# Reordering of the attention pipeline slot on ScalarE, VectorE and TensorE: high halves, mixed-low copies, turns and output pieces

A Trainium2 kernel in raw Bass, reviewed for correctness before it was run.

## The reference

~~~python
import numpy as np
import jax
import jax.numpy as jnp
def _softmax(x, axis=-1):
    return jax.nn.softmax(x, axis=axis)
def _gelu(x):
    return jax.nn.gelu(x, approximate=True)
def _silu(x):
    return jax.nn.silu(x)
def _sigmoid(x):
    return jax.nn.sigmoid(x)
def _layernorm(x, axis=-1, eps=1e-05):
    m = jnp.mean(x, axis=axis, keepdims=True)
    v = jnp.var(x, axis=axis, keepdims=True)
    return (x - m) / jnp.sqrt(v + eps)
def _scatter_add(tgt, idx, src, axis=0):
    return tgt.at[idx].add(src)
def _segment_sum(src, seg, n):
    return jax.ops.segment_sum(src, seg, n)
kernel_name = 'mk_seq_postln_d1_jaxref_r4_bf6818'
def setup_inputs(seed: int=0):
    np.random.seed(seed)
    _w = jnp.asarray
    def _L0_attn_setup():
        import jax, jax.numpy as jnp
        import numpy as np
        DIM = 256
        HEADS = 16
        HEAD_DIM = DIM // HEADS
        SCALE = HEAD_DIM ** (-0.5)
        def apply_rope(x, theta=10000.0):
            n, d = (x.shape[2], x.shape[3])
            seq = jnp.arange(n, dtype=jnp.float32)
            inv = 1.0 / theta ** (jnp.arange(0, d, 2, dtype=jnp.float32) / d)
            freqs = seq[:, None] * inv[None, :]
            cos = jnp.cos(freqs)[None, None]
            sin = jnp.sin(freqs)[None, None]
            x1, x2 = jnp.split(x, 2, axis=-1)
            return jnp.concatenate([x1 * cos - x2 * sin, x1 * sin + x2 * cos], axis=-1)
        key = jax.random.key(seed)
        ks = jax.random.split(key, 7)
        s = DIM ** (-0.5)
        return {'x': jax.random.normal(ks[0], (2, 512, DIM), dtype=jnp.float32), 'Wqkv': jax.random.normal(ks[1], (3 * DIM, DIM), dtype=jnp.float32) * s, 'bqkv': jax.random.normal(ks[2], (3 * DIM,), dtype=jnp.float32) * 0.02, 'Wpre': jax.random.normal(ks[3], (HEADS, HEADS), dtype=jnp.float32) * HEADS ** (-0.5), 'Wpost': jax.random.normal(ks[4], (HEADS, HEADS), dtype=jnp.float32) * HEADS ** (-0.5), 'Wout': jax.random.normal(ks[5], (DIM, DIM), dtype=jnp.float32) * s, 'bout': jax.random.normal(ks[6], (DIM,), dtype=jnp.float32) * 0.02}
    _L0_attn_in = _L0_attn_setup()
    def _L0_ffn_setup():
        import jax, jax.numpy as jnp
        import numpy as np
        LN_EPS = 1e-05
        NORM_EPS = 1e-12
        def _layernorm(x, gamma, beta):
            mu = x.mean(axis=-1, keepdims=True)
            var = ((x - mu) ** 2).mean(axis=-1, keepdims=True)
            return (x - mu) * jax.lax.rsqrt(var + LN_EPS) * gamma + beta
        def _l2norm(x, axis):
            n = jnp.sqrt((x ** 2).sum(axis=axis, keepdims=True))
            return x / jnp.maximum(n, NORM_EPS)
        key = jax.random.key(seed)
        ks = jax.random.split(key, 4)
        B, N, D, E, S, H = (64, 64, 256, 16, 16, 64)
        x = jax.random.normal(ks[0], (B, N, D), dtype=jnp.float32)
        mu = jax.random.normal(ks[1], (D, E, S), dtype=jnp.float32) / np.sqrt(D)
        w1 = jax.random.normal(ks[2], (E, D, H), dtype=jnp.float32) * np.sqrt(2.0 / D)
        w2 = jax.random.normal(ks[3], (E, H, D), dtype=jnp.float32) * np.sqrt(2.0 / (H + D))
        return {'x': x, 'ln_gamma': jnp.ones((D,), jnp.float32), 'ln_beta': jnp.zeros((D,), jnp.float32), 'mu': mu, 'scale': jnp.ones((1,), jnp.float32), 'w1': w1, 'b1': jnp.zeros((E, H), jnp.float32), 'w2': w2, 'b2': jnp.zeros((E, D), jnp.float32)}
    _L0_ffn_in = _L0_ffn_setup()
    _d = {'L0_attn_x': _L0_attn_in['x'], 'L0_attn_Wqkv': _L0_attn_in['Wqkv'], 'L0_attn_bqkv': _L0_attn_in['bqkv'], 'L0_attn_Wpre': _L0_attn_in['Wpre'], 'L0_attn_Wpost': _L0_attn_in['Wpost'], 'L0_attn_Wout': _L0_attn_in['Wout'], 'L0_attn_bout': _L0_attn_in['bout'], 'L0_ffn_ln_gamma': _L0_ffn_in['ln_gamma'], 'L0_ffn_ln_beta': _L0_ffn_in['ln_beta'], 'L0_ffn_mu': _L0_ffn_in['mu'], 'L0_ffn_scale': _L0_ffn_in['scale'], 'L0_ffn_w1': _L0_ffn_in['w1'], 'L0_ffn_b1': _L0_ffn_in['b1'], 'L0_ffn_w2': _L0_ffn_in['w2'], 'L0_ffn_b2': _L0_ffn_in['b2']}
    _x0 = _d['L0_attn_x']
    _d['L0_attn_x'] = jax.random.normal(jax.random.fold_in(jax.random.key(seed), 1), (4, 2048, 256), dtype=_x0.dtype)
    del _x0
    return _d
def reference(L0_attn_x, L0_attn_Wqkv, L0_attn_bqkv, L0_attn_Wpre, L0_attn_Wpost, L0_attn_Wout, L0_attn_bout, L0_ffn_ln_gamma, L0_ffn_ln_beta, L0_ffn_mu, L0_ffn_scale, L0_ffn_w1, L0_ffn_b1, L0_ffn_w2, L0_ffn_b2):
    def _L0_attn_ref(x, Wqkv, bqkv, Wpre, Wpost, Wout, bout):
        import jax, jax.numpy as jnp
        import numpy as np
        DIM = 256
        HEADS = 16
        HEAD_DIM = DIM // HEADS
        SCALE = HEAD_DIM ** (-0.5)
        def apply_rope(x, theta=10000.0):
            n, d = (x.shape[2], x.shape[3])
            seq = jnp.arange(n, dtype=jnp.float32)
            inv = 1.0 / theta ** (jnp.arange(0, d, 2, dtype=jnp.float32) / d)
            freqs = seq[:, None] * inv[None, :]
            cos = jnp.cos(freqs)[None, None]
            sin = jnp.sin(freqs)[None, None]
            x1, x2 = jnp.split(x, 2, axis=-1)
            return jnp.concatenate([x1 * cos - x2 * sin, x1 * sin + x2 * cos], axis=-1)
        b, n, _ = x.shape
        qkv = x @ Wqkv.T + bqkv
        q, k, v = jnp.split(qkv, 3, axis=-1)
        reshape = lambda t: t.reshape(b, n, HEADS, HEAD_DIM).transpose(0, 2, 1, 3)
        q, k, v = (reshape(q), reshape(k), reshape(v))
        q = apply_rope(q)
        k = apply_rope(k)
        logits = jnp.einsum('bhid,bhjd->bhij', q, k) * SCALE
        logits = jnp.einsum('bhij,gh->bgij', logits, Wpre)
        attn = jax.nn.softmax(logits, axis=-1)
        attn = jnp.einsum('bhij,gh->bgij', attn, Wpost)
        out = jnp.einsum('bhij,bhjd->bhid', attn, v)
        out = out.transpose(0, 2, 1, 3).reshape(b, n, DIM)
        return out @ Wout.T + bout
    def _L0_ffn_ref(x, ln_gamma, ln_beta, mu, scale, w1, b1, w2, b2):
        import jax, jax.numpy as jnp
        import numpy as np
        LN_EPS = 1e-05
        NORM_EPS = 1e-12
        def _layernorm(x, gamma, beta):
            mu = x.mean(axis=-1, keepdims=True)
            var = ((x - mu) ** 2).mean(axis=-1, keepdims=True)
            return (x - mu) * jax.lax.rsqrt(var + LN_EPS) * gamma + beta
        def _l2norm(x, axis):
            n = jnp.sqrt((x ** 2).sum(axis=axis, keepdims=True))
            return x / jnp.maximum(n, NORM_EPS)
        B, N, D = x.shape
        _, E, S = mu.shape
        xn = _layernorm(x, ln_gamma, ln_beta)
        x_unit = _l2norm(xn, axis=-1)
        mu_unit = _l2norm(mu, axis=0)
        logits = jnp.einsum('bnd,des->bnes', x_unit * scale, mu_unit)
        dispatch = jax.nn.softmax(logits, axis=1)
        combine = jax.nn.softmax(logits.reshape(B, N, E * S), axis=-1).reshape(B, N, E, S)
        slot_in = jnp.einsum('bnd,bnes->besd', xn, dispatch)
        h = jax.nn.gelu(jnp.einsum('besd,edh->besh', slot_in, w1) + b1[None, :, None, :], approximate=False)
        slot_out = jnp.einsum('besh,ehd->besd', h, w2) + b2[None, :, None, :]
        out = jnp.einsum('besd,bnes->bnd', slot_out, combine)
        return out
    x = L0_attn_x
    x = _layernorm(x + _L0_attn_ref(x, L0_attn_Wqkv, L0_attn_bqkv, L0_attn_Wpre, L0_attn_Wpost, L0_attn_Wout, L0_attn_bout), axis=-1)
    x = _layernorm(x + _L0_ffn_ref(x, L0_ffn_ln_gamma, L0_ffn_ln_beta, L0_ffn_mu, L0_ffn_scale, L0_ffn_w1, L0_ffn_b1, L0_ffn_w2, L0_ffn_b2), axis=-1)
    return x
_drawn_inputs = setup_inputs
def setup_inputs(seed=0):
    import zlib
    import numpy as np
    out = dict(_drawn_inputs(seed))
    spreads = {'L0_ffn_ln_gamma': (1.0, 0.6),
     'L0_ffn_ln_beta': (0.0, 0.726),
     'L0_ffn_b1': (0.0, 0.8),
     'L0_ffn_b2': (0.0, 0.318)}
    factors = {'L0_attn_bqkv': 3.563,
     'L0_attn_bout': 2.7,
     'L0_ffn_mu': 8.0,
     'L0_ffn_w1': 4.74,
     'L0_ffn_w2': 3.887}
    for name, (base, spread) in spreads.items():
        noise = np.random.default_rng([zlib.crc32(name.encode()), seed]).standard_normal(out[name].shape)
        drawn = base * np.exp(spread * noise) if base else spread * noise
        out[name] = jnp.asarray(drawn.astype(out[name].dtype))
    for name, factor in factors.items():
        out[name] = (out[name] * factor).astype(out[name].dtype)
    return out
~~~

## The kernel before

This version passed the check below.

Parts that the change does not touch are left out, as marked.

~~~python
from contextlib import ExitStack
import math
import concourse.bass as bass
from concourse import mybir
import numpy as np
F32 = mybir.dt.float32
F32R = mybir.dt.float32r
F16 = mybir.dt.float16
I32 = mybir.dt.int32
ALU = mybir.AluOpType
ACT = mybir.ActivationFunctionType
X = mybir.AxisListType.X
P = 128
B, N, DIM = 4, 2048, 256
H, HD = 16, 16
HALF = HD // 2
KT = DIM // P
QI = P // H
HQ = QI // 2
HP = P // 2
TI = 16
NIT = N // (TI * QI)
TG = 8
GI = TG * QI
JT = N // P
NC = 4
CW = N // NC
JC = JT // NC
JH = JT // 2
LC = 3
NL = LC * CW
N2 = N // 2
GQ = H // 4
E, S, HID = 16, 16, 64
ES = E * S
EP = E // 2
PSCALE = 1024.0
LIFT = 14
RLIFT = 24
MDROP = PSCALE * 2.0 ** -RLIFT
ASCALE, KSCALE = 256.0, 16.0
SSCALE = 1.0 / (ASCALE * KSCALE)
LN_EPS = 1e-5
NORM_EPS2 = 1e-24
MAGIC = 1597463007.0
LOW = -3.0e38
NEWTON = 3
PE_SLOT = dict(y=3, turn_u=11, logits=12, turn_c=15)
ACT_SLOT = dict(turn_u=11, weigh=13, turn_c=15)
DVE_SLOT = dict(residual=4, stats=4, seed1=5, centre=6, norm1=8, norm2=8, squares=8, seed2=9,
                keep=12, weigh=13, combine=14)
POOL_SLOT = dict(bias=1, root1=6, root2=10)
def seq_layer(nc, x, xT, wqk, wv, bqk, bv, wpre, wpost, imask, wout, bout, gamma, beta, mu, scale,
              w1, b1, w2, b2, cos_t, sin_t, ident_d, out):
    ctx = ExitStack()
    with ctx:
        def sb(name, shape, dt=F32):
            return ctx.enter_context(nc.sbuf_tensor(name, shape, dt))
        def sem(name):
            return ctx.enter_context(nc.semaphore(name))
        d_x1 = nc.dram_tensor("d_x1", (B, NIT, P, DIM), F32).ap()
        d_xn = nc.dram_tensor("d_xn", (B, NIT, P, DIM), F32).ap()
        d_lg = nc.dram_tensor("d_lg", (B, NIT, P, ES), F32).ap()
        d_ct = nc.dram_tensor("d_ct", (B, NIT, P, KT, P), F32).ap()
        big = sb("big", [P, JT * H * GI])
        PT = big[:, :].bitcast(F16).rearrange("p (j g s i) -> p j g s i", j=JT, g=H, s=2)
        KH = sb("KH", [P, KT, N], F16)
        KL = sb("KL", [P, KT, N], F16)
        V = sb("V", [P, JT, H, 2, HD], F16)
        Q = sb("Q", [P, KT, N])
        AH = sb("AH", [P, TG, KT, P], F16)
        AL = sb("AL", [P, TG, KT, P], F16)
# ... lines 73 to 143 left out
        XN = part(JT * (DIM + 1)).rearrange("p (r d) -> p r d", r=JT)
        LG = part(JT * ES).rearrange("p (r e) -> p r e", r=JT)
        CT = part(JT * ES).rearrange("p (r e) -> p r e", r=JT)
        MB = part(ES)
# ... lines 148 to 150 left out
        SO = part(KT * DIM).rearrange("p (k d) -> p k d", k=KT)
        HB = part(EP * S).rearrange("p (a s) -> p a s", a=EP)
# ... lines 153 to 159 left out
        psS = ctx.enter_context(nc.psum_tensor("psS", [P, NC, CW], F32))
        psP = ctx.enter_context(nc.psum_tensor("psP", [P, 2, CW], F32))
        psO = ctx.enter_context(nc.psum_tensor("psO", [P, CW], F32))
        psM = ctx.enter_context(nc.psum_tensor("psM", [P, CW], F32))
# ... lines 164 to 224 left out
        FROM_ONE = [s_A, s_nb, s_f, s_tot, s_rec, s_r0, s_rp, s_rh, s_rl, s_pl, s_plg, s_D, s_F, s_y, s_mx, s_exp, s_ph,
                    s_mh, s_ml, s_oc, s_CTc, s_t1, s_xb, s_st, s_nw]
        block = ctx.enter_context(nc.Block())
        wpost_2 = wpost.rearrange("(p two) g -> p two g", two=2)[:, 0, :]
        imask_2 = imask.rearrange("(p two) i -> p two i", two=2)[:, 0, :]
        CONSTS = [(wpre_s[:, :], wpre), (wpost_s[0:HP, :], wpost_2), (wpost_s[HP:P, :], wpost_2),
                  (imask_s[0:HP, :], imask_2), (imask_s[HP:P, :], imask_2), (bqk_s[:, :], bqk),
# ... lines 232 to 240 left out
        MEET = 3
        LEAD = TG - 1
        NW = 8 * NEWTON + 1
        MP_MAXT, MP_MB, MP_SLOTS = 1, 2, 3
        MP_SIT, MP_H, MP_SO = 4, 5, 6
        MP = 6 + JT
        MD_CM, MD_DG = 1, 2
        MD_MB = 3
        MD_SUB = 4
        MD_REC, MD_SI, MD_SIT, MD_HB, MD_HZ, MD_SO = 9, 10, 11, 12, 13, 14
        MD_ROW = MD_SO
        MD_OUT = MD_ROW + 2 * JT + 1 + 3 + 4 * NEWTON
        MD = MD_OUT + 4
        MA = 6
        @block.sync
        def _(sp):
# ... lines 257 to 265 left out
            with sp.Fori(0, B) as b:
# ... lines 267 to 271 left out
                def row_load(r):
                    R = b * NIT + r
                    sp.wait_ge(s_xb, R + 1)
                    sp.dma_start(xr[:, :], x[b][r]).then_inc(s_xr, 16)
                def row_stores(r):
                    R = b * NIT + r
# ... lines 278 to 294 left out
                row_load(NIT - 1)
                tiles = (b + 1) * (NIT * TI)
                sp.wait_ge(s_F, (b + 1) * (2 * NIT * NC) + NC)
                sp.wait_ge(s_A, tiles * 4 + 1)
# ... lines 299 to 319 left out
        def _(g):
# ... lines 321 to 325 left out
            with g.Fori(0, B) as b:
# ... lines 327 to 344 left out
                def mixq(it, t, fresh):
                    T = (b * NIT + it) * TI + t
                    if not fresh:
                        g.wait_ge(s_S, T * NC - (TG - 1) * NC)
                    g.wait_ge(s_A, T * 4 + 1)
                    for h in range(2):
                        i0 = it * (TI * QI) + (t * QI + h * HQ)
                        v = at[:, :, h * HP:(h + 1) * HP].rearrange("p k (g i) -> p k g i", g=H)
                        apart(g)
# ... lines 354 to 356 left out
                def mixq_high(it, t):
                    T = (b * NIT + it) * TI + t
                    g.wait_ge(s_A, T * 4 + 2 + 1)
                    apart(g)
                    g.tensor_copy(AH[:, t % TG, :, :], at[:, :, :]).then_inc(s_A, 1)
                def mixq_low(it, t):
                    T = (b * NIT + it) * TI + t
                    g.wait_ge(s_A, T * 4 + 3 + 1)
                    g.tensor_tensor(AL[:, t % TG, :, :], at[:, :, :], AH[:, t % TG, :, :],
                                    ALU.subtract).then_inc(s_A, 1)
                def add_bias(r):
                    R = b * NIT + r
# ... lines 369 to 371 left out
                def newton(r, n0, n1, v, y, z, last):
                    R = b * NIT + r
                    for n in range(n0, n1):
                        g.wait_ge(s_nw, R * NW + n + 1)
                        m = (n - 4 * NEWTON) % 4 if n >= 4 * NEWTON else n % 4
                        if n == last:
                            g.tensor_tensor(z, y, scale_s[:, :], ALU.mult).then_inc(s_nw, 1)
# ... lines 379 to 382 left out
                        elif m == 2:
                            apart(g)
                            g.tensor_scalar(z, z, -0.5, 1.5, ALU.mult, ALU.add).then_inc(s_nw, 1)
                        else:
                            g.tensor_tensor(y, y, z, ALU.mult).then_inc(s_nw, 1)
                def root1(r, n0, n1):
# ... lines 389 to 395 left out
                def roots(t, r, place):
# ... lines 397 to 403 left out
                    if 0 <= k < 2:
                        a0, a1 = ((0, 2), (2, 3), (3, 5), (5, 6))[place]
                        root2(r, 6 * k + a0, 6 * k + a1)
                        if k == 1 and place == 3:
                            root2(r, 12, 13)
                def low(T, t, early):
                    g.wait_ge(s_ph, T * 2 + 2 + 1)
                    if not early:
                        g.wait_ge(s_D, (T - 1) * 2 + 1)
                    g.tensor_tensor(pl[:, t % 2, NL:N], pr[:, t % 2, NL:N], ph[:, t % 2, NL:N],
# ... lines 414 to 425 left out
                def post(T, t):
# ... lines 427 to 429 left out
                    g.tensor_tensor(rp[:, :, :], rt[:, :].unsqueeze(1).broadcast_to([P, 2, HP]),
                                    rr[:, t % 2, :].unsqueeze(2).broadcast_to([P, 2, HP]), ALU.mult).then_inc(s_rp, 1)
                def post_high(T, t, early):
                    g.wait_ge(s_rp, T + 1 + 1)
                    if not early:
                        g.wait_ge(s_D, (T - 3) * 2 + 1)
                    apart(g)
# ... lines 437 to 441 left out
                def slot(it, t, first, work, live=True):
                    T = (b * NIT + it) * TI + t
                    one = not (first and t < 1)
                    t_1 = (t - 1) % TI
                    if one:
                        total(T - 1, t_1)
                    if live:
                        mixq(it, t + LEAD, first and t + LEAD < TG)
                    roots(t, work, 0)
                    if one:
                        first_half(T - 1, t_1)
                        post(T - 1, t_1)
                    if live:
                        mixq_high(it, t + LEAD)
                    if one:
                        post_high(T - 1, t_1, first and t < 5)
                    if live:
                        mixq_low(it, t + LEAD)
                    if one:
                        post_low(T - 1, t_1)
                    roots(t, work, 1)
                    if one:
                        low(T - 1, t_1, first and t < 3)
                    roots(t, work, 2)
                    if work is not None and t == POOL_SLOT["bias"]:
                        add_bias(work)
                    roots(t, work, 3)
                for t in range(LEAD):
                    mixq(0, t, True)
                    mixq_high(0, t)
                    mixq_low(0, t)
                for t in range(TI):
                    slot(0, t, True, None)
                for it in range(1, NIT - 1):
                    for t in range(TI):
                        slot(it, t, False, it - 1)
                for t in range(TI):
                    slot(NIT - 1, t, False, NIT - 2, t + LEAD < TI)
                slot(NIT, 0, False, None, False)
                add_bias(NIT - 1)
# ... lines 482 to 486 left out
        def _(a):
            barrier(a, 1)
            with a.Fori(0, B) as b:
# ... lines 490 to 502 left out
                def bound(T, t, h):
# ... lines 504 to 506 left out
                    a.activation(nb[:, p, h:h + 1], top[:, p, m:m + 1], ACT.Copy, bias=LIFT * math.log(2.0),
                                 scale=-SSCALE).then_inc(s_nb, 1)
                def exps(T, t, h, early):
                    p = t % 2
                    a.wait_ge(s_nb, T * 2 + h + 1 + 1)
                    if not early:
                        a.wait_ge(s_pl, (T - 2) * 2 + h + 1 + 1)
                        if h == 0:
                            a.wait_ge(s_tot, T - 2 + 1 + 1)
                        else:
                            a.wait_ge(s_plg, T - 2 + 1 + 1)
                    a.activation(pr[:, p, h * N2:(h + 1) * N2], psS[:, 2 * h:2 * h + 2, :].rearrange("p c n -> p (c n)"),
                                 ACT.Exp, bias=nb[:, p, h:h + 1], scale=SSCALE,
                                 accum_out=sums[:, p, h:h + 1]).then_inc(s_exp, 1)
                def factor(T, t, early):
                    p = t % 2
                    if not early:
                        a.wait_ge(s_r0, T - 2 + 1 + 1)
                    a.activation(f0[:, p:p + 1], nb[:, p, 0:1], ACT.Exp, bias=nb[:, p, 1:2], scale=-1.0).then_inc(s_f, 1)
                def mixed_high(T, t, c, Gd):
                    hf, ih = c // 2, c % 2
                    a.wait_ge(s_D, T * 2 + hf + 1 + 1)
                    if t % TG == 0:
                        a.wait_ge(s_F, Gd * NC + 2 * hf + 2)
                    i0 = (t % TG) * QI + ih * HQ
                    a.activation(PT[:, hf * JH:(hf + 1) * JH, :, 0, i0:i0 + HQ],
                                 psP[:, ih, :].rearrange("p (j g i) -> p j g i", j=JH, g=H),
                                 ACT.Copy, scale=MDROP).then_inc(s_mh, 1)
                def highs(T, t, h, early):
                    cs = slice(h * N2, (h + 1) * N2)
                    a.wait_ge(s_exp, T * 2 + h + 1 + 1)
                    if not early:
                        a.wait_ge(s_D, (T - 2) * 2 + h + 1 + 1)
                    a.activation(ph[:, t % 2, cs], pr[:, t % 2, cs], ACT.Copy).then_inc(s_ph, 1)
                def turn(r):
                    R = b * NIT + r
                    a.wait_ge(s_xuT, R + 1)
                    a.activation(xuT[:, :, :], psM[:, 0:DIM].rearrange("p (k n) -> p k n", k=KT),
                                 ACT.Copy).then_inc(s_xuTc, 1)
                def weigh(r):
                    R = b * NIT + r
                    a.wait_ge(s_nrm, R + 1)
                    a.activation(ew[:, :], lg[:, :], ACT.Exp, bias=nrm[:, 0:1], scale=1.0,
                                 accum_out=es_[:, 0:1]).then_inc(s_E, 1)
                def store_c(r):
                    R = b * NIT + r
                    a.wait_ge(s_CT, R + 1)
                    a.activation(cT[:, :, :], psM[:, 0:ES].rearrange("p (k n) -> p k n", k=KT),
                                 ACT.Copy).then_inc(s_CTc, 1)
                def slot(it, t, first, work, live=True):
                    T = (b * NIT + it) * TI + t
                    G = (b * NIT + it) * 2
                    early = first and t < 2
                    def mixed(c):
                        if not (first and t < 2):
                            mixed_high(T - 2, (t - 2) % TI, c, G + (t - 2) // TG)
                    mixed(0)
                    mixed(1)
                    if live:
                        bound(T, t, 0)
                        exps(T, t, 0, early)
                        highs(T, t, 0, early)
                    mixed(2)
                    mixed(3)
                    if live:
                        bound(T, t, 1)
                        exps(T, t, 1, early)
                        factor(T, t, early)
                        highs(T, t, 1, early)
                    if work is not None and t == ACT_SLOT["turn_u"]:
                        turn(work)
                    if work is not None and t == ACT_SLOT["weigh"]:
                        weigh(work)
                    if work is not None and t == ACT_SLOT["turn_c"]:
                        store_c(work)
                for t in range(TI):
                    slot(0, t, True, None)
                for it in range(1, NIT):
                    for t in range(TI):
                        slot(it, t, False, it - 1)
                slot(NIT, 0, False, None, False)
                slot(NIT, 1, False, None, False)
                turn(NIT - 1)
                weigh(NIT - 1)
                store_c(NIT - 1)
                barrier(a, b * MEET + 3)
                for q in range(4):
                    a.wait_ge(s_md, b * MD + MD_SUB + q + 1)
                    v = LG[:, 4 * q:4 * q + 4, :]
                    a.activation(v, v, ACT.Exp).then_inc(s_ma, 1)
                a.wait_ge(s_md, b * MD + MD_HZ)
                for e2 in range(2):
                    rows = slice(e2 * HID, (e2 + 1) * HID)
                    a.activation(HDg[rows, :, e2 * S:(e2 + 1) * S], HB[rows, :, :], ACT.Gelu)\
                        .then_inc(s_ma, 1)
                barrier(a, b * MEET + 4)
        @block.vector
        def _(v):
            v.wait_ge(s_const, 16 * len(CONSTS))
            v.tensor_scalar(wout_s[:, :, :], wout_s[:, :, :], 1.0 / PSCALE, None, ALU.mult).then_inc(s_setup, 1)
            v.wait_ge(s_setup, 2)
            v.tensor_scalar(wpre_q[:, :], wpre_s[:, :], ASCALE * float(HD) ** -0.5, None, ALU.mult).then_inc(s_setup, 1)
            v.tensor_tensor(rt[:, :].rearrange("p (g i) -> p g i", g=H),
                            wpost_s[:, :].unsqueeze(2).broadcast_to([P, H, HQ]),
                            imask_s[:, 0:QI:2].unsqueeze(1).broadcast_to([P, H, HQ]), ALU.mult).then_inc(s_setup, 1)
            v.wait_ge(s_setup, 4)
            v.tensor_scalar(rt[:, :], rt[:, :], 2.0 ** RLIFT, None, ALU.mult).then_inc(s_setup, 1)
            v.wait_ge(s_setup, 5)
            v.sem_inc(s_setup, 1)
            sq = big[:, 0:KT * ES].rearrange("p (k e) -> p k e", k=KT)
            mv_, my, mz, mi = (big[:, 1024 + 256 * k:1280 + 256 * k] for k in range(4))
# ... lines 618 to 637 left out
            with v.Fori(0, B) as b:
# ... lines 639 to 680 left out
                def row_bound(T, t):
                    v.wait_ge(s_mx, T * 3 + 2 + 1)
                    v.tensor_tensor(top[:, t % 2, 2:3], top[:, t % 2, 0:1], top[:, t % 2, 1:2], ALU.max).then_inc(s_mx, 1)
                def mixed_low(T, t, c):
                    v.wait_ge(s_mh, T * NC + c + 1 + 1)
                    hf, ih = c // 2, c % 2
                    i0 = (t % TG) * QI + ih * HQ
                    js = slice(hf * JH, (hf + 1) * JH)
                    v.scalar_tensor_tensor(out=PT[:, js, :, 1, i0:i0 + HQ],
# ... lines 690 to 698 left out
                def recip(T, t):
                    p = t % 2
                    v.wait_ge(s_tot, T + 1 + 1)
                    v.reciprocal(rr[:, p, 1:2], tot[:, p:p + 1]).then_inc(s_rec, 1)
                def low(T, t, h, early):
                    cs = (slice(0, N2), slice(N2, NL))[h]
                    v.wait_ge(s_ph, T * 2 + h + 1 + 1)
                    if not early:
                        v.wait_ge(s_D, (T - 2) * 2 + h + 1 + 1)
                    v.tensor_tensor(pl[:, t % 2, cs], pr[:, t % 2, cs], ph[:, t % 2, cs], ALU.subtract)\
                        .then_inc(s_pl, 1)
                STEPS = ("stats", "aggr", "var1", "var2", "half1", "centre", "norm2", "squares", "var3", "half2",
                         "column", "recip")
                DV = len(STEPS)
# ... lines 713 to 716 left out
                def residual(r):
                    R = b * NIT + r
# ... lines 719 to 721 left out
                def stats(r):
                    R = b * NIT + r
                    v.wait_ge(s_t1, R + 1 + 1)
                    done(v.bn_stats(st[:, :], t1[:, :]))
                def aggr(r):
                    R = b * NIT + r
# ... lines 728 to 730 left out
                def variances(r):
                    R = b * NIT + r
# ... lines 733 to 736 left out
                def halve1(r):
                    R = b * NIT + r
                    after(R, "var2")
                    done(v.tensor_scalar(ir[:, :], vr[:, :].bitcast(I32), 1, None, ALU.logical_shift_right))
                def seed1(r):
                    R = b * NIT + r
# ... lines 743 to 747 left out
                def norm1(r):
                    R = b * NIT + r
# ... lines 750 to 753 left out
                def norm2(r):
                    R = b * NIT + r
# ... lines 756 to 759 left out
                def squares(r):
                    R = b * NIT + r
# ... lines 762 to 765 left out
                def bound(r):
                    R = b * NIT + r
                    after(R, "squares")
                    done(v.tensor_scalar(vq[:, :], tt[:, 0:1], NORM_EPS2, None, ALU.max))
                def halve2(r):
                    R = b * NIT + r
                    after(R, "var3")
                    done(v.tensor_scalar(iq[:, :], vq[:, :].bitcast(I32), 1, None, ALU.logical_shift_right))
                def seed2(r):
                    R = b * NIT + r
                    after(R, "half2")
                    v.tensor_scalar(yq[:, :].bitcast(I32), iq[:, :], -1.0, MAGIC, ALU.mult, ALU.add).then_inc(s_sq, 1)
                def keep(r):
                    R = b * NIT + r
# ... lines 780 to 782 left out
                def row_max(r):
                    R = b * NIT + r
# ... lines 785 to 788 left out
                def esum(r):
                    R = b * NIT + r
                    v.wait_ge(s_E, R + 1)
                    done(v.reciprocal(er[:, 0:1], es_[:, 0:1]))
                def combine(r):
                    R = b * NIT + r
                    after(R, "recip")
                    v.tensor_scalar(ew[:, :], ew[:, :], er[:, 0:1], None, ALU.mult).then_inc(s_C, 1)
                def rows(t, r, place):
                    if r is None:
                        return
                    D_ = DVE_SLOT
# ... lines 801 to 803 left out
                    elif place == 1:
                        if t == D_["residual"]:
                            residual(r)
                        if t == D_["norm1"]:
                            norm1(r)
                        if t == D_["weigh"]:
                            row_max(r)
                        if t == D_["combine"]:
                            esum(r)
                        if t == D_["seed2"]:
                            bound(r)
                        if t == D_["centre"]:
                            centre(r)
                    elif place == 2:
                        if t == D_["stats"]:
                            stats(r)
                        if t == D_["seed1"]:
                            halve1(r)
                        if t == D_["norm2"]:
                            norm2(r)
                        if t == D_["weigh"]:
                            column(r)
                        if t == D_["combine"]:
                            combine(r)
                        if t == D_["seed2"]:
                            halve2(r)
                    elif place == 3:
                        if t == D_["keep"]:
                            keep(r)
                        if t == D_["seed1"]:
                            seed1(r)
                        if t == D_["squares"]:
                            squares(r)
                        if t == D_["seed2"]:
                            seed2(r)
                        if t == D_["stats"]:
                            aggr(r)
                def slot(it, t, first, work, live=True):
                    T = (b * NIT + it) * TI + t
                    two = not (first and t < 2)
                    one = not (first and t < 1) and (live or t < 1)
                    t_1, t_2 = (t - 1) % TI, (t - 2) % TI
                    if live:
                        half_max(T, t, 0)
                    if one:
                        recip(T - 1, t_1)
                    rows(t, work, 0)
                    if t % TG == 3 and not (first and t < TG):
                        out_copy((b * NIT + it) * 2 + t // TG - 1, (t // TG + 1) % 2, b * NIT + it - (1 if t < TG else 0))
                    if two:
                        mixed_low(T - 2, t_2, 0)
                        mixed_low(T - 2, t_2, 1)
                    rows(t, work, 1)
                    if one:
                        low(T - 1, t_1, 1, first and t < 3)
                    if live:
                        half_max(T, t, 1)
                        row_bound(T, t)
                    rows(t, work, 2)
                    if two:
                        mixed_low(T - 2, t_2, 2)
                        mixed_low(T - 2, t_2, 3)
                    if live:
                        low(T, t, 0, first and t < 2)
                    rows(t, work, 3)
                for t in range(TI):
                    slot(0, t, True, None)
                for it in range(1, NIT):
                    for t in range(TI):
                        slot(it, t, False, it - 1)
                slot(NIT, 0, False, None, False)
                slot(NIT, 1, False, None, False)
                out_copy((b + 1) * (NIT * 2) - 1, 1, b * NIT + NIT - 1)
                for step in (residual, stats, aggr, variances, halve1, seed1, centre, norm1, norm2, squares, bound,
                             halve2, seed2, keep, row_max, column, esum, combine):
                    step(NIT - 1)
                barrier(v, b * MEET + 3)
                m0 = b * MD
                v.wait_ge(s_mp, b * MP + MP_MAXT)
                v.tensor_reduce(cm, psM[:, 0:ES].rearrange("p (k n) -> p k n", k=KT), X, ALU.max).then_inc(s_md, 1)
                v.wait_ge(s_md, m0 + MD_CM)
                v.tensor_tensor(dg, ident[:, :].unsqueeze(1).broadcast_to([P, KT, P]),
                                cm.unsqueeze(2).broadcast_to([P, KT, P]), ALU.mult).then_inc(s_md, 1)
                v.wait_ge(s_mp, b * MP + MP_MB)
                v.tensor_copy(MB, psM[:, 0:ES]).then_inc(s_md, 1)
                v.wait_ge(s_md, m0 + MD_MB)
                v.wait_ge(s_ld, b * 128 + 128)
                for q in range(4):
                    w = LG[:, 4 * q:4 * q + 4, :]
                    if q == 0:
                        v.memset(XN[:, :, DIM:DIM + 1], 1.0).then_inc(s_md, 1)
                    v.tensor_tensor(w, w, MB.unsqueeze(1).broadcast_to([P, 4, ES]), ALU.subtract).then_inc(s_md, 1)
                v.wait_ge(s_mp, b * MP + MP_SLOTS)
                v.reciprocal(rslot, psS[:, 0:2, DIM:DIM + 1].rearrange("p k a -> p (k a)")).then_inc(s_md, 1)
                v.wait_ge(s_md, m0 + MD_REC)
                v.tensor_tensor(si, psS[:, 0:2, 0:DIM], rslot.unsqueeze(2).broadcast_to([P, KT, DIM]),
                                ALU.mult).then_inc(s_md, 1)
                v.wait_ge(s_mp, b * MP + MP_SIT)
                v.tensor_copy(siT, psS[:, 2, :].rearrange("p (k e) -> p k e", k=KT)).then_inc(s_md, 1)
                v.wait_ge(s_mp, b * MP + MP_H)
                v.tensor_tensor(HB, psS[:, 3, 0:EP * S].rearrange("p (a s) -> p a s", a=EP),
                                b1_s.unsqueeze(2).broadcast_to([P, EP, S]), ALU.add).then_inc(s_md, 1)
                v.memset(HDg, 0.0).then_inc(s_md, 1)
                v.wait_ge(s_mp, b * MP + MP_SO)
                v.tensor_tensor(SO, psP[:, :, 0:DIM], b2_s, ALU.add).then_inc(s_md, 1)
# ... lines 909 to 944 left out
        def _(pe):
# ... lines 946 to 950 left out
            with pe.Fori(0, B) as b:
# ... lines 952 to 971 left out
                barrier(pe, b * MEET + 2)
                def scores(T, t, c, fresh):
                    k8 = t % TG
                    if c == 0:
                        pe.wait_ge(s_A, T * 4 + 4 + 1)
                    if not fresh:
                        pe.wait_ge(s_exp, (T - 1) * 2 + c // 2 + 1 + 1)
                    n = 0
# ... lines 980 to 984 left out
                    mm.then_inc(s_S, 1)
                def turn(T, t, hf, fresh):
                    if hf == 0:
                        pe.wait_ge(s_rl, T + 1 + 1)
                        pe.wait_ge(s_pl, T * 2 + 1 + 1)
                    else:
                        pe.wait_ge(s_pl, T * 2 + 2 + 1)
                        pe.wait_ge(s_plg, T + 1 + 1)
                    if not fresh:
                        pe.wait_ge(s_ml, T * NC + 2 * hf + 1)
                    for j in range(JH):
                        cs = slice((hf * JH + j) * P, (hf * JH + j + 1) * P)
                        for n, (p_, r_) in enumerate(((ph, rh), (ph, rl), (pl, rh))):
                            for ih in range(2):
                                rows = slice(ih * HP, (ih + 1) * HP)
                                mm = pe.matmul(psP[:, ih, j * HP:(j + 1) * HP], p_[rows, t % 2, cs],
                                               r_[rows, t % 4, hf, :], start=n == 0, stop=n == 2,
                                               tile_position=(ih * HP, 0))
                    mm.then_inc(s_D, 1)
                def output(Tn, Gd, pieces):
                    if 0 in pieces:
                        pe.wait_ge(s_oc, Gd + 1)
                    for c in pieces:
                        pe.wait_ge(s_ml, Tn * NC - NC + c // 2 * 2 + 2 + 1)
                        for j in range(c * JC, (c + 1) * JC):
                            for q in range(GQ):
                                for w in range(4):
                                    g_ = 4 * q + w
                                    mm = pe.matmul(psO[32 * w:32 * w + 32, q * P:(q + 1) * P],
                                                   V[:, j, g_, :, :], PT[:, j, g_, :, :],
                                                   start=j == 0 and q == 0, stop=j == JT - 1,
                                                   skip_group_check=True, tile_position=(0, 32 * w))
                        mm.then_inc(s_F, 1)
                def y(r):
                    R = b * NIT + r
                    pe.wait_ge(s_oc, R * 2 + 2 + 1)
                    pe.wait_ge(s_CTc, R + 1)
                    for q in range(GQ):
                        mm = pe.matmul(psM[:, 0:DIM], ot[:, q, :], wout_s[:, q, :], start=q == 0, stop=q == GQ - 1)
                    mm.then_inc(s_y, 1)
                def turn_u(r):
                    R = b * NIT + r
                    pe.wait_ge(s_xn, R + 1)
                    for k in range(KT):
                        mm = pe.transpose(psM[:, k * P:(k + 1) * P], xn[:, k * P:(k + 1) * P], ident[:, :])
                    mm.then_inc(s_xuT, 1)
                def logits(r):
                    R = b * NIT + r
                    pe.wait_ge(s_xuTc, R + 1)
                    for k in range(KT):
                        mm = pe.matmul(psM[:, 0:ES], xuT[:, k, :], mu_s[:, k, :], start=k == 0, stop=k == KT - 1)
                    mm.then_inc(s_L, 1)
                def turn_c(r):
                    R = b * NIT + r
                    pe.wait_ge(s_C, R + 1)
                    for k in range(KT):
                        mm = pe.transpose(psM[:, k * P:(k + 1) * P], ew[:, k * P:(k + 1) * P], ident[:, :])
                    mm.then_inc(s_CT, 1)
                def slot(it, t, first, work, live=True):
                    T = (b * NIT + it) * TI + t
                    two = not (first and t < 2)
                    t_2 = (t - 2) % TI
                    fresh = first and t == 2
                    def pieces(*which):
                        if t % TG == 2 and not (first and t < TG):
                            output(T - 2, (b * NIT + it) * 2 + t // TG - 1, which)
                    if live:
                        scores(T, t, 0, first and t < 1)
                    pieces(0)
                    if live:
                        scores(T, t, 1, first and t < 1)
                    pieces(1)
                    if two:
                        turn(T - 2, t_2, 0, fresh)
                    if work is not None and t == PE_SLOT["turn_u"]:
                        turn_u(work)
                    if live:
                        scores(T, t, 2, first and t < 1)
                    pieces(2)
                    if live:
                        scores(T, t, 3, first and t < 1)
                    pieces(3)
                    if work is not None and t == PE_SLOT["logits"]:
                        logits(work)
                    if two:
                        turn(T - 2, t_2, 1, False)
                    if work is not None and t == PE_SLOT["y"]:
                        y(work)
                    if work is not None and t == PE_SLOT["turn_c"]:
                        turn_c(work)
                for t in range(TI):
                    slot(0, t, True, None)
                for it in range(1, NIT):
                    for t in range(TI):
                        slot(it, t, False, it - 1)
                slot(NIT, 0, False, None, False)
                slot(NIT, 1, False, None, False)
                Tl = (b * NIT + NIT) * TI
                output(Tl, (b + 1) * (NIT * 2) - 1, range(NC))
                for work in (y, turn_u, logits, turn_c):
                    work(NIT - 1)
                barrier(pe, b * MEET + 3)
                m0 = b * MP
                for k in range(KT):
                    mm = pe.transpose(psM[:, k * P:(k + 1) * P], colmax[:, k * P:(k + 1) * P], ident[:, :])
                mm.then_inc(s_mp, 1)
                pe.wait_ge(s_md, b * MD + MD_DG)
                for k in range(KT):
                    mm = pe.matmul(psM[:, k * P:(k + 1) * P], ones[:, :], dg[:, k, :], start=True, stop=True)
                mm.then_inc(s_mp, 1)
                for r in range(JT):
                    if r % 4 == 0:
                        pe.wait_ge(s_ma, b * MA + r // 4 + 1)
                    for k in range(KT):
                        mm = pe.matmul(psS[:, k, 0:DIM + 1], LG[:, r, k * P:(k + 1) * P], XN[:, r, :],
                                       start=r == 0, stop=r == JT - 1)
                mm.then_inc(s_mp, 1)
                pe.wait_ge(s_md, b * MD + MD_SI)
                for k in range(KT):
                    for h in range(KT):
                        o0 = h * ES + k * P
                        mm = pe.transpose(psS[:, 2, o0:o0 + P], si[:, k, h * P:(h + 1) * P], ident[:, :])
                mm.then_inc(s_mp, 1)
                pe.wait_ge(s_md, b * MD + MD_SIT)
                for e in range(E):
                    e2, a_ = e % 2, e // 2
                    for k in range(KT):
                        mm = pe.matmul(psS[e2 * HID:(e2 + 1) * HID, 3, a_ * S:(a_ + 1) * S],
                                       w1_s[:, k, e, :], siT[:, k, e * S:(e + 1) * S],
# ... lines 1114 to 1131 left out
def _tables():
# ... lines 1133 to 1135 left out
    for f in (np.cos, np.sin):
        t = f(freqs.astype(np.float64)).astype(np.float32).T
        both.append(np.ascontiguousarray(np.tile(t, (H, 1))))
    return both
def kernel(**inputs):
# ... lines 1141 to 1144 left out
    order = (np.arange(H)[:, None] * HD + np.arange(HALF)[None, :]).reshape(-1)
    rows = np.concatenate([order, order + HALF, DIM + order, DIM + order + HALF])
    def halves(m):
        return m.reshape(KT, P, -1).transpose(1, 0, 2)
# ... lines 1149 to 1151 left out
    wo = np.tile(a["attn_Wout"].T.reshape(GQ, 4, 1, HD, DIM).transpose(1, 2, 3, 0, 4), (1, 2, 1, 1, 1))
    wo = wo.reshape(P, GQ, DIM)
    arrays = dict(
        x=a["attn_x"].reshape(B, NIT, P, DIM),
        xT=a["attn_x"].transpose(0, 2, 1).reshape(B, KT, P, N).transpose(0, 2, 1, 3),
        wqk=halves(wq[rows].T), wv=halves(wq[2 * DIM:].T),
        bqk=a["attn_bqkv"][rows].reshape(4, P).T, bv=wide(a["attn_bqkv"][2 * DIM:]),
        wpre=np.repeat(a["attn_Wpre"].T, HALF, axis=0), wpost=np.repeat(a["attn_Wpost"].T, QI, axis=0),
        imask=np.tile(np.eye(QI, dtype=np.float32), (H, 1)),
# ... lines 1161 to 1169 left out
    args = {k: nc.dram_tensor("in_" + k, v.shape, F32, kind="ExternalInput").ap() for k, v in arrays.items()}
    out = nc.dram_tensor("out_0", (B, NIT, P, DIM), F32, kind="ExternalOutput").ap()
# ... lines 1172 to 1175 left out
~~~

## The change

The change reshuffles the work inside each software-pipelined slot so that engines wait less on each other. ScalarE delays the second-half `highs` to the next slot. VectorE drains `psP` at the start of its slot and takes the remaining `mixed_low` calls before the second `half_max`. TensorE interleaves both `turn` halves between score chunks, and the first of the four output pieces moves one slot earlier, so the next group's first tile finds its part of `PT` free sooner.

~~~diff
--- before.py
+++ after.py
@@ -561,19 +561,20 @@
                         if not (first and t < 2):
                             mixed_high(T - 2, (t - 2) % TI, c, G + (t - 2) // TG)
                     mixed(0)
                     mixed(1)
+                    if not (first and t < 1) and (live or t < 1):
+                        highs(T - 1, (t - 1) % TI, 1, first and t < 3)
                     if live:
                         bound(T, t, 0)
                         exps(T, t, 0, early)
-                        highs(T, t, 0, early)
                     mixed(2)
                     mixed(3)
                     if live:
+                        highs(T, t, 0, early)
                         bound(T, t, 1)
                         exps(T, t, 1, early)
                         factor(T, t, early)
-                        highs(T, t, 1, early)
                     if work is not None and t == ACT_SLOT["turn_u"]:
                         turn(work)
                     if work is not None and t == ACT_SLOT["weigh"]:
                         weigh(work)
@@ -842,29 +843,28 @@
                     T = (b * NIT + it) * TI + t
                     two = not (first and t < 2)
                     one = not (first and t < 1) and (live or t < 1)
                     t_1, t_2 = (t - 1) % TI, (t - 2) % TI
+                    if two:
+                        mixed_low(T - 2, t_2, 0)
+                        mixed_low(T - 2, t_2, 1)
                     if live:
                         half_max(T, t, 0)
                     if one:
                         recip(T - 1, t_1)
                     rows(t, work, 0)
                     if t % TG == 3 and not (first and t < TG):
                         out_copy((b * NIT + it) * 2 + t // TG - 1, (t // TG + 1) % 2, b * NIT + it - (1 if t < TG else 0))
-                    if two:
-                        mixed_low(T - 2, t_2, 0)
-                        mixed_low(T - 2, t_2, 1)
-                    rows(t, work, 1)
                     if one:
                         low(T - 1, t_1, 1, first and t < 3)
+                    rows(t, work, 1)
+                    if two:
+                        mixed_low(T - 2, t_2, 2)
+                        mixed_low(T - 2, t_2, 3)
+                    rows(t, work, 2)
                     if live:
                         half_max(T, t, 1)
                         row_bound(T, t)
-                    rows(t, work, 2)
-                    if two:
-                        mixed_low(T - 2, t_2, 2)
-                        mixed_low(T - 2, t_2, 3)
-                    if live:
                         low(T, t, 0, first and t < 2)
                     rows(t, work, 3)
                 for t in range(TI):
                     slot(0, t, True, None)
@@ -1044,31 +1044,31 @@
                     T = (b * NIT + it) * TI + t
                     two = not (first and t < 2)
                     t_2 = (t - 2) % TI
                     fresh = first and t == 2
-                    def pieces(*which):
-                        if t % TG == 2 and not (first and t < TG):
-                            output(T - 2, (b * NIT + it) * 2 + t // TG - 1, which)
+                    def piece(c):
+                        if t % TG == (1 if c == 0 else 2) and not (first and t < TG):
+                            output(T - t % TG, (b * NIT + it) * 2 + t // TG - 1, (c,))
                     if live:
                         scores(T, t, 0, first and t < 1)
-                    pieces(0)
+                    piece(1)
+                    if two:
+                        turn(T - 2, t_2, 0, fresh)
                     if live:
                         scores(T, t, 1, first and t < 1)
-                    pieces(1)
-                    if two:
-                        turn(T - 2, t_2, 0, fresh)
+                    piece(2)
                     if work is not None and t == PE_SLOT["turn_u"]:
                         turn_u(work)
                     if live:
                         scores(T, t, 2, first and t < 1)
-                    pieces(2)
-                    if live:
-                        scores(T, t, 3, first and t < 1)
-                    pieces(3)
+                    piece(3)
                     if work is not None and t == PE_SLOT["logits"]:
                         logits(work)
                     if two:
                         turn(T - 2, t_2, 1, False)
+                    if live:
+                        scores(T, t, 3, first and t < 1)
+                    piece(0)
                     if work is not None and t == PE_SLOT["y"]:
                         y(work)
                     if work is not None and t == PE_SLOT["turn_c"]:
                         turn_c(work)
~~~

## The check

The check is the build for the chip, then a run in the instruction-level simulator with its race detector on. The run must end, and the outputs must be finite and agree with the reference within bounds. The ways it can end:

A. it passes
B. a data race: two accesses to the same memory (SBUF, PSUM or DRAM) that nothing orders, a PSUM bank conflict among them
C. a semaphore race: a wait that different increments can meet, or an increment or clear that is not ordered with a wait and can change what the wait sees
D. deadlock or hang: instructions wait on each other for ever, whether the build finds the cycle, the simulator stops, or the run times out
E. NaN or inf turns up in an output or on the way
F. wrong values: finite, but they differ from the reference by more than the check allows
G. a read of memory that was never written or still holds another tile's data, or an access out of bounds
H. the build refuses the kernel: no space, an operand or instruction that the hardware rules do not allow, or a check of the builder such as low-precision accumulation
I. the chip stops the program with an error

## The review, before the run

**ScalarE order.** `highs(T - 1, ..., 1)` now runs in slot T before `highs(T, t, 0)`, so `s_ph` still counts (T-1,1), (T,0), (T,1).
- The early flag `first and t < 3` matches T-1 < 2.
- The guard `(live or t < 1)` runs it once in the tail, for the last tile.
- Its `s_D` wait needs turn(T-3,1), which TensorE finished in slot T-1.
- Each `exps` refills its half of `pr` only after `s_pl` for that half of T-2, and for the second half also after `s_plg`, and those follow the `highs` of that half. Safe.

**VectorE order.** `mixed_low` 0 and 1 need `mixed_high` 0 and 1, which need turn(T-2,0).
- `low(T-1,1)` needs `highs(T-1,1)`, which ScalarE issues before `bound(T,0)`.
- `low(T,0)` needs `highs(T,0)`, which precedes `bound(T,1)`. `row_bound` precedes that `low`.
- The `rows` places keep their mutual order. Safe.

**Cycle hunt in one slot.** scores(T,0) → turn(T-2,0) → mixed_high 0,1 → mixed_low 0,1 → turn(T-2,1) → mixed_high 2,3 → mixed_low 2,3.
- Alongside it, scores(T,1) → half_max 0 → bound and exps 0.
- scores(T,3) → half_max 1 → bound 1.
- Nothing in the chain needs a later item on its own engine, so there is no deadlock.

**`psP` and `psS`.** `turn` half 0 waits for all `mixed_low` of T-3, and half 1 waits for pieces 0 and 1 of T-2. Scores wait for the exponentials of T-1 on the same bank pair. Both are unchanged and safe.

**Output pieces in the steady state.** `output(T - t % TG, ...)` gives the same `Tn` at t%8 = 1 and 2.
- Piece 0 at the end of the t%8 = 1 slot waits for `s_ml` of tile T-2, chunks 0 and 1. VectorE supplies these in that same slot, after the earlier turn.
- `PT` reuse waits for `s_F >= Gd * NC + 2 * hf + 2`. Pieces 1, 2 and 3 still come before the turns that need them.
- `s_oc` protects `psO` at piece 0. Safe.

**Output pieces in the tail: the least trusted place.** Formerly `pieces` fired only at t%8 = 2, so `slot(NIT, 0, ...)` and `slot(NIT, 1, ...)` issued none. The explicit `output(Tl, (b + 1) * (NIT * 2) - 1, range(NC))` then issued all four.
- Now `piece(0)` fires at t%8 = 1 and is not gated by `live`. In `slot(NIT, 1, False, None, False)` it calls `output(T - 1, ...)` with T-1 = Tl and group (b*NIT+NIT)*2-1, the very group the explicit call handles.
- The explicit call is not in the diff and still runs `range(NC)`. The last group therefore issues pieces 0, 0, 1, 2, 3.

**Values.** The repeat alone does no numerical harm. `start=j == 0 and q == 0` clears the bank's written bits per quadrant (the Trainium skill, PSUM page), so the accumulation restarts.

**Count.** `mm.then_inc(s_F, 1)` now fires five times for that group.
- NIT = 16 gives 32 groups per batch. SP's visible wait `(b + 1) * (2 * NIT * NC) + NC` is 132 for b = 0, which implies a base of 4.
- Before the last group `s_F` is 128. Piece 0 makes 129, its repeat 130, piece 1 131, piece 2 132 and piece 3 133.
- The value 132, meant as "all four done", arrives with piece 3 still to run. Piece 3 is 4 × 4 × 4 = 64 matmuls.

**Consequence.** VectorE's tail call `out_copy((b + 1) * (NIT * 2) - 1, 1, ...)` has an elided body. It must copy `psO` under the four-piece count, so it starts at 132.
- It then reads the `psO` bank while TensorE writes the last quarter of the keys into it. Nothing else orders the two. This happens already in batch 0.
- SP's wait is released one piece early as well.
- In later batches `s_F` stays ahead by b, so the `PT` waits of `mixed_high` also open early, while TensorE still reads those halves.

Beyond the base of 4, all `s_F` increments come from TensorE in order, so this is an early release and not an ambiguous semaphore. Without a race report it would show as wrong values, since the copy misses part of the sum.

Chances: A 4%, B 82%, C 4%, D 2%, E 1%, F 5%, G 1%, H 0.5%, I 0.5%.

Forecast: B

## The result

The version failed with a data race.

~~~text
PsumBankConflict: PSUM bank conflict (core 0): DVE READ(psO) and the earlier PE WRITE(psO) both use PSUM bank 6, partitions 0-31, and nothing orders them: the earlier instruction is PE instruction #39165 and engine DVE is only synchronized with PE instructions through #39128. Two engines may not access one 2048-byte PSUM bank within the same 32-partition quadrant at the same time, reads included and whether or not their bytes overlap (here partitions 0-31 on PE and 0-127 on DVE): the bank is one single-ported RAM per partition and the hardware does not arbitrate. On trn2 the NEFF runs to completion and NRT reports TRAINIUM_NC_ERROR_TYPE_PSUM_COLLISION (NRT_EXEC_COMPLETED_WITH_ERR, code 1004), a colliding read can return corrupted data and a colliding Activation or DVE write is mostly dropped; measured for every pairing of a PE write, an Activation read or write and a DVE read or write in one block, clean across quadrants and across banks. Order the two with a semaphore wait, or put them on different banks. (neuron-cc's scheduler fences such pairs, in a pass concourse does not run; Tile serializes the accesses to each PSUM bank.)
Prior Instruction I-87924 :  PE Matmult out=[dt.float32@psO_set+128:[[512, 32], [1, 128]]] in=[dt.float16@big_set+29184:[[32768, 128], [1, 128]], dt.float16@V_set+7296:[[8192, 128], [1, 32]]] start_tensor_calc=False stop_tensor_calc=False tile_size=(128, 32) tile_position=(0, 0) 
Current Instruction I-40717 : DVE TensorReduce wait:S[s_y]>=R[DVE_tmp_26974] out=[dt.float32@ot_set+64:[[512, 128], [128, 4], [1, 64]]] in=[dt.float32@psO_set:[[512, 128], [128, 4], [1, 64], [64, 2]]] op=AluOpType.add axis=AxisListType.X  update:S[s_oc]++1
~~~

## The repair

A later version passed the same check. Against the failing version:

~~~diff
--- before.py
+++ after.py
@@ -1074,19 +1074,19 @@
                         turn_c(work)
                 for t in range(TI):
                     slot(0, t, True, None)
                 for it in range(1, NIT):
                     for t in range(TI):
                         slot(it, t, False, it - 1)
                 slot(NIT, 0, False, None, False)
                 slot(NIT, 1, False, None, False)
                 Tl = (b * NIT + NIT) * TI
-                output(Tl, (b + 1) * (NIT * 2) - 1, range(NC))
+                output(Tl, (b + 1) * (NIT * 2) - 1, range(1, NC))
                 for work in (y, turn_u, logits, turn_c):
                     work(NIT - 1)
                 barrier(pe, b * MEET + 3)
                 m0 = b * MP
                 for k in range(KT):
                     mm = pe.transpose(psM[:, k * P:(k + 1) * P], colmax[:, k * P:(k + 1) * P], ident[:, :])
                 mm.then_inc(s_mp, 1)
                 pe.wait_ge(s_md, b * MD + MD_DG)
                 for k in range(KT):
~~~

## Why

**The fault.** `piece(c)` now fires piece 0 at `t % TG == 1` and does not look at `live`. In the drain slot `slot(NIT, 1, False, None, False)`, t = 1, so it calls `output(T - t % TG, (b * NIT + it) * 2 + t // TG - 1, (c,))`. That is tile Tl and group (b+1)*NIT*2 - 1. The old helper fired only at `t % TG == 2`, which no drain slot reaches. The unchanged call below, `output(Tl, (b + 1) * (NIT * 2) - 1, range(NC))`, therefore issues piece 0 of the same group again. TensorE runs pieces 0, 0, 1, 2, 3.

**The count.** Each piece ends with `mm.then_inc(s_F, 1)`. NIT is 16, so a batch has 32 groups. SP's wait, `(b + 1) * (2 * NIT * NC) + NC`, is 132 for b = 0, which makes the base 4. `s_F` stands at 128 before the last group. The two piece 0s bring it to 130, piece 1 to 131 and piece 2 to 132. The value meant to say "four pieces done" arrives with piece 3 still to run.

**The message.**
- The DVE read writes `ot` at offset 64, the second half. That fits the tail call `out_copy((b + 1) * (NIT * 2) - 1, 1, ...)`.
- The PE write reads `V` at 7296 = 14·512 + 4·32, and `PT` at 29184 = 14·2048 + 4·128. So j = 14 and g_ = 4, hence q = 1 and w = 0, matching `psO` offset 128 on partitions 0-31. With JC = 4, j = 14 lies in piece 3.
- Within piece 3 this matmul has index 2·16 + 4 = 36, counted from 0. If piece 3 starts at #39129, it is #39165, as reported. DVE is synchronised through #39128, which is then the last matmul of piece 2. That is where the arithmetic puts `s_F` at 132.

**Why only this copy.** In an ordinary slot with t%8 = 3, VectorE runs `mixed_low(T - 2, t_2, 0)` before `out_copy`. That follows `turn(T - 2, t_2, 0)`, which TensorE issues in the same slot, after piece 3 of the slot before, so the read is ordered even without an exact `s_F`. In the tail, the last `turn` comes before the explicit `output` call, and only the `s_F` count orders the read.

**The repair.** The one changed line is `output(Tl, (b + 1) * (NIT * 2) - 1, range(1, NC))`. Piece 0 is left to the drain slot, and the explicit call adds pieces 1 to 3. The group again gives four increments, so 132 means that piece 3 is done, and each batch adds exactly 128. This cures the cause and also drops 64 repeated matmuls in each batch. The repaired version passed, with the reordered ScalarE, VectorE and TensorE slots unchanged, so none of that reordering was at fault on its own under this check.

**Not settled.** The body of `out_copy` is left out; its wait on `s_F` is inferred from the synchronisation point. The message does not name the batch. Batch 0 fits, because `s_F` is already off by one there. What the outputs would have been without the race check was not run, and nothing printed shows later batches with the faulty count.

## On a chip

It would be expected to do harm on a chip. The Trainium skill's PSUM page reports that a TensorE write and a VectorE read in the same bank and quadrant at the same time raise `PSUM_COLLISION`, that the run ends with status 1004 and that the reads mostly return wrong data. By the code, the copy may also start before piece 3 has added the last quarter of the keys, so even a read that missed the collision could take an incomplete sum.

## The review in hindsight

The forecast was right, and so was the mechanism. The deciding step was to carry the new trigger into the drain slots ("Now `piece(0)` fires at t%8 = 1 and is not gated by `live`") and set it beside the untouched `range(NC)`. The count to 132 with piece 3 outstanding matches the synchronisation point in the message.

One consequence is true of the `s_F` wait alone and is no hazard: "the `PT` waits of `mixed_high` also open early, while TensorE still reads those halves". `mixed_high` first waits on `s_D` for `turn(T - 2, ...)`. In the t%8 = 2 slot, `turn` half 0 follows `piece(1)`, and half 1 follows `piece(3)`. That wait already places the pieces that read those halves before the overwrite, whatever `s_F` says. Reading the `s_D` line together with the TensorE slot order would have shown it.

The forecast did not depend on that claim. It concerned later batches, and the reported conflict is on `psO`.

## What to carry to other kernels

When work in a software pipeline moves to an earlier slot, evaluate its trigger in the prologue and drain slots too, and compare it with any explicit call after the loop that finishes the same work. Count the increments of the last group against the absolute value its consumer waits for, because one extra increment makes a completion count arrive one step early. Then ask whether another wait also orders the consumer: here the copies in ordinary slots had one, and the tail copy rested on the count alone.
